# A change to a kernel

A Trainium2 kernel in Tile for eight cores. Each change is traced through the code before it is run; then its result is given, and at the end why.

## The inputs

From the reference program:

~~~python
kernel_name = 'mk_vit_tower_postln_d1_tok_img768_r4_ac5911'
~~~

The reference program's inputs, by name, type and shape, before any split over the cores:

~~~text
x: bfloat16 [32, 64, 64, 3]
L0_tok_W: bfloat16 [768, 192]
L0_tok_b: bfloat16 [192]
L0_tok_pos_emb: bfloat16 [16, 192]
L0_attn_Wq: bfloat16 [192, 192]
L0_attn_bq: bfloat16 [192]
L0_attn_Wk: bfloat16 [192, 192]
L0_attn_bk: bfloat16 [192]
L0_attn_Wv: bfloat16 [192, 192]
L0_attn_bv: bfloat16 [192]
L0_attn_Wout: bfloat16 [192, 192]
L0_attn_bout: bfloat16 [192]
L0_ffn_W1: bfloat16 [8, 192, 768]
L0_ffn_b1: bfloat16 [8, 768]
L0_ffn_W2: bfloat16 [8, 768, 192]
L0_ffn_b2: bfloat16 [8, 192]
L0_ffn_Wr: bfloat16 [192, 8]
L0_ffn_br: bfloat16 [8]
~~~

## The kernel

This version passes the check below.

~~~python
import numpy as np
import concourse.bass as bass
from concourse import mybir
from concourse.libnrt import PhysicalAddress, get_dma_mask_from_physical, logical_to_physical_core_id
BF = mybir.dt.bfloat16
F32 = mybir.dt.float32
AF = mybir.ActivationFunctionType
ALU = mybir.AluOpType
AX = mybir.AxisListType
ALLC = ("core_a", "core_b", "hbm")
GROUPS = [list(range(8))]
BANK = 2048
def input_shard_spec():
    return {
        "x": (None, ("core_a", "core_b"), "hbm", None),
        "L0_tok_pos_emb": (ALLC, None),
        "L0_ffn_W1": (ALLC, None, None),
        "L0_ffn_b1": (ALLC, None),
        "L0_ffn_W2": (ALLC, None, None),
    }
WARM = [18, 0, 4]
def _consts():
    c = np.zeros((128, 18), np.float32)
    p = np.arange(128)
    c[:, 0] = (p // 16) % 2 == 0
    c[:, 1] = (p // 16) % 2 == 1
    c[:, 2:18] = (p[:, None] % 16) == np.arange(16)[None, :]
    return c
def _halves(src, dst):
    mask = get_dma_mask_from_physical(src, dst)
    bits = [e for e in range(16) if mask >> e & 1]
    n = len(bits) // 2
    return [sum(1 << e for e in bits[n * h : n * h + n]) for h in range(2)]
def _gather(cc, arm, outs, src):
    rank = arm.logical % 8
    chip = [
        logical_to_physical_core_id(arm.logical - rank + r, arm.node_id_4, trn_type="TRN2") for r in range(8)
    ]
    to = PhysicalAddress.from_phys(chip[0], node_id=arm.node_id_4)
    n = src.shape[0] // 2
    cc.remote_dma_fused(
        [
            bass.RemoteDMATransfer(
                dma_engine_mask=mask,
                srcs=[src[n * w : n * w + n, :]],
                dsts=[bass.Dst(outs[rank // 4][:, rank % 4, w, :], rid=to.rid, pnc=to.pnc, write_sem=cc.sems[rank // 4].sem)],
            )
            for w, mask in enumerate(_halves(chip[rank], chip[0]))
        ]
    )
    if rank == 0:
        for h in range(2):
            inc = sum(m.bit_count() for c in chip[4 * h : 4 * h + 4] for m in _halves(c, chip[0]))
            cc.wait_inc(cc.sems[h], inc, acquire=[outs[h][:]])
def _bf16(v):
    bits = np.array([v], np.float32).view(np.uint32) & np.uint32(0xFFFF0000)
    return float(bits.view(np.float32)[0])
def kernel(tc, ins, outs):
    nc = tc.nc
    ET = mybir.EngineType
    consts = nc.inline_tensor(_consts(), name="consts")
    with tc.sbuf_pool(name="sb", bufs=1) as sb, tc.psum_pool(name="ps", bufs=1) as ps:
        with tc.manual_schedule(engines={ET.PE, ET.Activation, ET.DVE, ET.Pool}):
            _emit(tc, nc, ins, outs, consts, sb, ps)
def _emit(tc, nc, ins, outs, consts, sb, ps):
    def S(name, shape, dt=BF):
        return sb.tile(shape, dt, name=name)
    def P(name, shape, bank, dt=F32):
        return ps.tile(shape, dt, name=name, offset=bank * BANK)
    cst = S("cst", [128, 18], F32)
    ident = S("ident", [128, 128])
    X = S("X", [128, 4, 2, 48])
    Wtok = S("Wtok", [99, 4, 2, 192])
    xT = S("xT", [99, 2, 4, 64])
    Wnat = [S(f"Wnat{i}", [96, 2, 193 if i == 3 else 192]) for i in range(4)]
    WT = [S(f"WT{i}", [97, 2, 192]) for i in range(4)]
    Wr = S("Wr", [128, 2, 8])
    brr = S("brr", [64, 8])
    W1a = S("W1a", [128, 768])
    W1b = S("W1b", [128, 768])
    b1p = S("b1p", [128, 768])
    ones = S("ones", [128, 512])
    W2 = S("W2", [128, 6, 192])
    b2r = S("b2r", [128, 192])
    names = ["L0_attn_Wk", "L0_attn_Wq", "L0_attn_Wv", "L0_attn_Wout"]
    bnames = ["L0_attn_bk", "L0_attn_bq", "L0_attn_bv", "L0_attn_bout"]
    junk = S("junk", [128, 128])
    nc.vector.memset(junk[:], 0.0)
    nc.scalar.preload_act_table_set("exp_and_friends")
    nc.scalar.copy(b1p[:].rearrange("p (a b) -> p a b", a=6), junk[:].unsqueeze(1).to_broadcast([128, 6, 128]))
    def ldW(i):
        nc.sync.dma_start(out=Wnat[i][:, :, 0:192], in_=ins[names[i]].rearrange("(t p) e -> p t e", p=96))
    nc.sync.dma_start(out=X[:].rearrange("p r w c -> p (r w c)"), in_=ins["x"].rearrange("i (g r) w c -> (i g) (r w c)", g=4))
    ldW(1)
    Wtd = ins["L0_tok_W"].rearrange("(g p r) e -> p g (r e)", g=4, r=2)
    for g in (0, 2):
        nc.sync.dma_start(out=Wtok[0:96, g : g + 2].rearrange("p g r e -> p g (r e)"), in_=Wtd[:, g : g + 2])
    ldW(0)
    ldW(2)
    nc.sync.dma_start(out=cst[:], in_=consts[:, :])
    nc.sync.dma_start(out=WT[0][96:97, 1, :], in_=ins[bnames[0]][:].unsqueeze(0))
    ldW(3)
    nc.sync.dma_start(out=b1p[0:1, :], in_=ins["L0_ffn_b1"][:, :])
    W1d = ins["L0_ffn_W1"][0]
    nc.sync.dma_start(out=W1a[:], in_=W1d[0:128, :])
    nc.sync.dma_start(out=W1b[0:64, :], in_=W1d[128:192, :])
    nc.sync.dma_start(out=W1b[64:128, :], in_=W1d[128:192, :])
    nc.sync.dma_start(out=W2[:], in_=ins["L0_ffn_W2"][0].rearrange("(p k) d -> p k d", k=6))
    C3 = S("C3", [96, 2, 192])
    nc.vector.memset(ident[:], 0.0)
    nc.vector.memset(xT[96:99, 1, 3, :], 1.0)
    nc.gpsimd.dma_start(out=Wtok[96:98, 3, 1, :], in_=ins["L0_tok_pos_emb"][:, :])
    nc.gpsimd.dma_start(out=Wtok[98:99, 3, 1, :], in_=ins["L0_tok_b"][:].unsqueeze(0))
    nc.gpsimd.affine_select(
        out=ident[:], in_=ident[:], compare_op=ALU.not_equal, fill=1.0, base=0, pattern=[[-1, 128]], channel_multiplier=1
    )
    nc.gpsimd.tensor_copy(
        xT[96:98, 1, 3, :].rearrange("p (w i) -> p w i", w=2), ident[96:98, 96:98].unsqueeze(2).to_broadcast([2, 2, 32])
    )
    for i in (1, 2):
        nc.gpsimd.dma_start(out=WT[i][96:97, 1, :], in_=ins[bnames[i]][:].unsqueeze(0))
    hT = S("hT", [97, 2, 64])
    attnT = S("attnT", [97, 2, 64])
    hsA = S("hsA", [128, 64])
    hsB = S("hsB", [128, 64])
    everyA = [S(f"everyA{h}", [128, 8, 32]) for h in range(2)]
    everyB = S("everyB", [128, 8, 64])
    Vx = S("Vx", [128, 6, 4, 17])
    Wx = S("Wx", [128, 320])
    farS = S("farS", [128, 128])
    econst = S("econst", [64, 8], F32)
    dps = [P(f"dp{b}", [128, 128], b) for b in (3, 1, 0, 5)]
    def warm(n, w=0, cols=128):
        for _ in range(n):
            nc.tensor.matmul(dps[w][0:cols], junk[:, 0:cols], junk[:], start=True, stop=True)
    nc.vector.memset(hT[96:97, 1, :], 1.0)
    nc.vector.memset(attnT[96:97, 1, :], 1.0)
    nc.vector.memset(Vx[:], 0.0)
    for g in range(4):
        nc.vector.memset(Vx[32 * g : 32 * g + 32, :, g, 16], 1.0)
    nc.vector.memset(ones[:], 1.0)
    A = S("A", [128, 8, 16])
    nc.vector.memset(A[64:128], 0.0)
    nc.vector.memset(C3[:], -1.0 / 64)
    nc.gpsimd.affine_select(
        out=C3[:], in_=C3[:], compare_op=ALU.not_equal, fill=191.0 / 64, base=0, pattern=[[96, 2], [-1, 192]], channel_multiplier=1
    )
    nc.vector.memset(farS[:], 1e29)
    nc.gpsimd.affine_select(
        out=farS[:], in_=farS[:], compare_op=ALU.not_equal, fill=0.0, base=0, pattern=[[-1, 128]], channel_multiplier=1
    )
    nc.gpsimd.dma_start(
        out=Wnat[3][:, :, 192:193], in_=ins[bnames[3]].rearrange("(t p o) -> p t o", t=2, o=1), allow_slow_non_contiguous=True
    )
    nc.gpsimd.dma_start(out=b2r[:], in_=ins["L0_ffn_b2"][:, :].unsqueeze(1).to_broadcast([8, 16, 192]))
    nc.gpsimd.dma_start(out=Wr[:, 0, :], in_=ins["L0_ffn_Wr"][0:128, :])
    nc.gpsimd.dma_start(out=Wr[0:64, 1, :], in_=ins["L0_ffn_Wr"][128:192, :])
    nc.gpsimd.dma_start(out=brr[:], in_=ins["L0_ffn_br"][:].unsqueeze(0).to_broadcast([64, 8]))
    outr = [S(f"outr{h}", [32, 4, 2, 192]) for h in range(2)]
    for h in range(2):
        nc.gpsimd.memset(outr[h][:], 0.0)
    maskS = cst[0:96, 0:2]
    maskD = cst[0:64, 2:18]
    warm(WARM[0])
    X2 = [S(f"X2{w}", [128, 192]) for w in range(2)]
    xps = [P(f"xps{r}", [96, 2, 128], r, BF) for r in range(2)]
    for w in range(2):
        nc.vector.tensor_copy(X2[w][:].rearrange("p (r c) -> p r c", r=4), X[:, :, w, :])
    for r in range(2):
        for w in range(2):
            for c in range(0, 96, 32):
                nc.tensor.transpose(xps[r][c : c + 32, w, :], X2[w][:, r + 2 * c : r + 2 * c + 63 : 2], ident[:])
    for g in (0, 2):
        for r in range(2):
            src = xps[r][:].rearrange("p w (i g) -> p g w i", g=4)[:, g : g + 2]
            dst = xT[0:96, r, g : g + 2].rearrange("p g (w i) -> p g w i", w=2)
            if r == 1:
                nc.scalar.copy(dst, src)
            else:
                nc.vector.tensor_copy(dst, src)
    epsc = S("epsc", [128, 2])
    nc.vector.memset(epsc[:], 0.0)
    for col, left in enumerate((np.sqrt(192 * 9e-5), np.sqrt(96 * 1e-5))):
        for row in (0, 32, 64):
            part = _bf16(left)
            nc.vector.memset(epsc[row : row + 1, col : col + 1], part)
            left -= part
    nc.vector.memset(Wx[:], 0.0)
    nc.vector.memset(econst[:], float(np.e))
    def wtrans(i, tiles, blocks=((0, 0), (0, 1), (1, 0), (1, 1))):
        for ti, to in blocks:
                for c in range(0, 96, 32):
                    nc.tensor.transpose(
                        tiles(ti, to)[c : c + 32],
                        Wnat[i][:, to, ti * 96 + c : ti * 96 + c + 32],
                        ident[0:96, 0:96],
                    )
    def kk(t):
        return 96 + t
    wq = P("wq", [96, 2, 192], 6, BF)
    wk0 = P("wk0", [96, 192], 5, BF)
    wk1 = [P(f"wk1{i}", [96, 96], (6, 0)[i], BF) for i in range(2)]
    wv = P("wv", [96, 2, 192], 3, BF)
    wo = P("wo", [97, 2, 192], 4)
    wtrans(1, lambda ti, to: wq[:, ti, to * 96 : to * 96 + 96])
    nc.scalar.copy(WT[1][0:96], wq[:])
    hps = [P("hps0", [96, 64], 2), P("hps1", [96, 64], 7)]
    order = [(g, r) for gg in (0, 2) for r in (0, 1) for g in (gg, gg + 1)]
    def emb(t, i):
        g, r = order[i]
        n = 99 if i == 7 else 96
        for c in range(0, 96, 32):
            nc.tensor.matmul(
                hps[t][c : c + 32, :],
                Wtok[0:n, g, r, t * 96 + c : t * 96 + c + 32],
                xT[0:n, r, g, :],
                start=i == 0,
                stop=i == 7,
            )
    for i in (0, 2, 4):
        for t in range(2):
            emb(t, i)
            emb(t, i + 1)
    for i in (6, 7):
        for t in range(2):
            emb(t, i)
    nc.vector.tensor_copy(hT[0:96, 0, :], hps[0][:])
    nc.scalar.copy(hT[0:96, 1, :], hps[1][:])
    wtrans(0, lambda ti, to: wk1[to] if ti else wk0[:, to * 96 : to * 96 + 96])
    nc.scalar.copy(WT[0][0:96, 0], wk0[:])
    for to in range(2):
        nc.vector.tensor_copy(WT[0][0:96, 1, to * 96 : to * 96 + 96], wk1[to][:])
    kps = [P(f"kps{t}", [96, 64], (0, 2)[t]) for t in range(2)]
    qps = [P(f"qps{t}", [96, 64], (1, 4)[t]) for t in range(2)]
    qTm = [S(f"qTm{t}", [96, 2, 64]) for t in range(2)]
    kT = [S(f"kT{t}", [96, 64]) for t in range(2)]
    def proj(i, dst):
        for to in range(2):
            for t in range(2):
                for c in range(0, 96, 32):
                    nc.tensor.matmul(
                        dst[to][c : c + 32],
                        WT[i][0 : kk(t), t, to * 96 + c : to * 96 + c + 32],
                        hT[0 : kk(t), t, :],
                        start=t == 0,
                        stop=t == 1,
                    )
    proj(1, [qps[0][:], qps[1][:]])
    for t in range(2):
        nc.vector.tensor_tensor(
            out=qTm[t][:],
            in0=qps[t][:].unsqueeze(1).to_broadcast([96, 2, 64]),
            in1=maskS.unsqueeze(2).to_broadcast([96, 2, 64]),
            op=ALU.mult,
        )
    wtrans(2, lambda ti, to: wv[:, ti, to * 96 : to * 96 + 96], ((0, 0),))
    proj(0, [kps[0][:], kps[1][:]])
    wtrans(2, lambda ti, to: wv[:, ti, to * 96 : to * 96 + 96], ((0, 1), (1, 0), (1, 1)))
    for t in range(2):
        nc.scalar.copy(kT[t][:], kps[t][:])
    nc.vector.tensor_copy(WT[2][0:96], wv[:])
    def vproj():
        for hh in range(2):
            for t in range(2):
                nc.tensor.matmul(
                    vps[hh][64 * hh : 64 * hh + 64, :],
                    hT[0 : kk(t), t, :],
                    WT[2][0 : kk(t), t, hh * 96 : hh * 96 + 96],
                    start=t == 0,
                    stop=t == 1,
                )
    vps = [P(f"vps{i}", [128, 96], (2, 0)[i]) for i in range(2)]
    rps = P("rps", [64, 193], 3)
    sps = P("sps", [128, 3, 512], 5)
    for hh in range(2):
        for w in range(2):
            g = 2 * hh + w
            for j in range(3):
                for p in range(2):
                    nc.tensor.matmul(
                        sps[32 * g : 32 * g + 32, j, 32 * p : 32 * p + 32],
                        qTm[hh][32 * j : 32 * j + 32, p, 32 * w : 32 * w + 32],
                        kT[hh][32 * j : 32 * j + 32, 32 * w : 32 * w + 32],
                        start=True,
                        stop=True,
                    )
    vproj()
    for t in range(2):
        nc.tensor.matmul(rps[:, 0:192], hT[0:96, t, :], C3[:, t, :], start=t == 0, stop=False)
    nc.tensor.matmul(rps[:, 192:193], ones[:, 0:64], epsc[:, 0:1], start=False, stop=False)
    for ti in range(2):
        for to in range(2):
            nc.tensor.matmul(
                wo[:, ti, :], Wnat[3][:, to, ti * 96 : ti * 96 + 97], C3[:, to, :], start=to == 0, stop=to == 1
            )
    sview = sps[:, :, 0:64].rearrange("p j (s k) -> p s j k", s=2)
    smax = [S(f"smax{i}", [128, 3], F32) for i in range(2)]
    sd = [S(f"sd{i}", [128, 3, 32], F32) for i in range(2)]
    E = [S(f"E{i}", [128, 96]) for i in range(2)]
    PT = [S(f"PT{i}", [128, 96]) for i in range(2)]
    avp = [P(f"avp{i}", [96, 4, 17], i) for i in range(2)]
    rec = [S(f"rec{i}", [96, 4], F32) for i in range(2)]
    an = S("an", [96, 4, 2, 16])
    def vcopy(eng, g):
        eng(Vx[32 * g : 32 * g + 32, :, g, 0:16], vps[g // 2][32 * g : 32 * g + 32, :].rearrange("p (h d) -> p h d", d=16))
    for i in range(2):
        nc.vector.tensor_reduce(out=smax[i][:], in_=sview[:, i], axis=AX.X, op=ALU.max)
    for i in range(2):
        nc.vector.tensor_tensor(
            out=sd[i][:], in0=sview[:, i], in1=smax[i][:].unsqueeze(2).to_broadcast([128, 3, 32]), op=ALU.subtract
        )
    vcopy(nc.scalar.copy, 0)
    vcopy(nc.scalar.copy, 1)
    vcopy(nc.vector.tensor_copy, 3)
    for i in range(2):
        nc.scalar.activation(E[i][:], sd[i][:].rearrange("p j k -> p (j k)"), AF.Exp, scale=0.25)
    vcopy(nc.scalar.copy, 2)
    nc.scalar.copy(WT[3][:], wo[:])
    nc.scalar.preload_act_table_set("abs_reciprocal_sqrt_and_small")
    far = P("far", [128, 128], 2)
    nc.tensor.matmul(far[:], farS[:], ident[:], start=True, stop=True)
    rps2 = P("rps2", [64, 192], 7)
    for t in range(2):
        nc.tensor.matmul(rps2[:], hT[0:96, t, :], C3[:, t, :], start=t == 0, stop=False)
    warm(WARM[1], 1)
    for i in range(2):
        nc.vector.transpose(PT[i][:], E[i][:])
    for i in range(2):
        for j in range(3):
            nc.tensor.matmul(
                avp[i][32 * j : 32 * j + 32], PT[i][:, 32 * j : 32 * j + 32], Vx[:, 2 * j + i, :, :], start=True, stop=True
            )
    fpp = P("fpp", [128, 2, 512], 5)
    fps = [fpp[:, k, :] for k in range(2)] + [P(f"fps{k}", [128, 512], (4, 7, 2, 3)[k - 2])[:] for k in range(2, 6)]
    b1v = b1p[:].rearrange("d (p k) -> d k p", k=6)
    def bias(k):
        nc.tensor.matmul(fps[k], b1v[:, k, :], ones[:], start=True, stop=False)
    bias(0)
    bias(1)
    bias(2)
    for i in range(2):
        nc.vector.reciprocal(rec[i][:], avp[i][:, :, 16])
    for i, lo, hi in ((0, 0, 4), (1, 0, 2), (1, 2, 4)):
        nc.vector.tensor_tensor(
            out=an[:, lo:hi, i, :],
            in0=avp[i][:, lo:hi, 0:16],
            in1=rec[i][:, lo:hi].unsqueeze(2).to_broadcast([96, hi - lo, 16]),
            op=ALU.mult,
        )
    for t in range(2):
        nc.vector.transpose(attnT[0:96, t, :], an[:, 2 * t : 2 * t + 2].rearrange("p g s d -> p (g s d)"))
    for dst in (rps, rps2):
        for t in range(2):
            for c in (0, 32):
                nc.tensor.matmul(
                    dst[c : c + 32, 0:192], attnT[0 : kk(t), t, c : c + 32], WT[3][0 : kk(t), t, :], start=False, stop=t == 1
                )
    dq = P("dq", [128, 128], 1)
    for _ in range(WARM[2]):
        nc.tensor.matmul(dq[:], junk[:], junk[:], start=True, stop=True)
    def meansq(src, nm, scale=1.0):
        sq = S("sq" + nm, src.shape)
        ss = S("ss" + nm, [64, 1], F32)
        nc.scalar.activation(sq[:], src, AF.Square, scale=scale, accum_out=ss[:])
        return ss
    rc = S("rc", [64, 192])
    dg = S("dg", [64, 64])
    ss = meansq(rps[:], "a", 192**-0.5)
    nc.scalar.activation(dg[:], far[0:64, 0:64], AF.Abs_reciprocal_sqrt, bias=ss[:])
    nc.vector.tensor_copy(rc[:], rps2[:])
    tpA = P("tpA", [128, 64], 1)
    tpB = P("tpB", [128, 64], 0)
    nc.tensor.matmul(tpA[:], rc[:, 0:128], dg[:], start=True, stop=True)
    nc.tensor.matmul(tpB[0:64, :], rc[:, 128:192], dg[:], start=True, stop=True)
    nc.tensor.matmul(tpB[64:128, :], rc[:, 128:192], dg[:], start=True, stop=True)
    nc.scalar.copy(hsA[:], tpA[:])
    nc.vector.tensor_copy(hsB[:], tpB[:])
    nc.scalar.preload_act_table_set("gelu_apprx_tanh_and_others")
    with tc.collective(
        replica_groups=GROUPS, shared_outs=[everyA[0][:], everyA[1][:], everyB[:]], sems=3, stream="x"
    ) as cc:
        for i, (e, h) in enumerate(((everyA[0], hsA[:, 0:32]), (everyA[1], hsA[:, 32:64]), (everyB, hsB[:]))):
            inc = cc.remote_dma_broadcast_einops(e[:], h, remote_sem=cc.sems[i], repeat="R p f -> S p R f")
        for i, e in enumerate((everyA[0], everyA[1], everyB)):
            cc.wait_inc(cc.sems[i], inc, acquire=[e[:]])
    w2m = S("w2m", [128, 7], F32)
    W2c = S("W2c", [128, 6, 192])
    b2c = S("b2c", [128, 192])
    nc.vector.reduce_sum(w2m[:, 0:3], W2[:, 0:3], axis=AX.X)
    bias(3)
    lps = P("lps", [64, 8], 1)
    nc.tensor.matmul(lps[:], hsA[:], Wr[:, 0, :], start=True, stop=False)
    nc.tensor.matmul(lps[:], hsB[0:64, :], Wr[0:64, 1, :], start=False, stop=True)
    bias(4)
    bias(5)
    lg = S("lg", [64, 8], F32)
    top = S("top", [64, 8], F32)
    ld = S("ld", [64, 8], F32)
    ee = S("ee", [64, 8], F32)
    esum = S("esum", [64, 1], F32)
    erec = S("erec", [64, 1], F32)
    gm = S("gm", [64, 8], F32)
    nc.vector.tensor_tensor(out=lg[:], in0=lps[:], in1=brr[:], op=ALU.add)
    nc.vector.max(top[:], lg[:])
    nc.vector.tensor_scalar(out=ld[:], in0=lg[:], scalar1=top[:, 0:1], scalar2=None, op0=ALU.subtract)
    nc.gpsimd.tensor_tensor(out=ee[:], in0=econst[:], in1=ld[:], op=ALU.pow)
    nc.vector.reduce_sum(w2m[:, 3:6], W2[:, 3:6], axis=AX.X)
    nc.vector.reduce_sum(w2m[:, 6:7], b2r[:], axis=AX.X)
    nc.vector.tensor_scalar(out=w2m[:], in0=w2m[:], scalar1=1.0 / 192, scalar2=None, op0=ALU.mult)
    for k in range(6):
        nc.vector.tensor_scalar(out=W2c[:, k, :], in0=W2[:, k, :], scalar1=w2m[:, k : k + 1], scalar2=None, op0=ALU.subtract)
    nc.vector.reduce_sum(esum[:], ee[:], axis=AX.X)
    nc.vector.reciprocal(erec[:], esum[:])
    nc.vector.scalar_tensor_tensor(out=gm[:], in0=lg[:], scalar=top[:, 1:2], in1=ee[:], op0=ALU.is_ge, op1=ALU.mult)
    nc.vector.scalar_tensor_tensor(
        out=A[0:64],
        in0=gm[:].unsqueeze(2).to_broadcast([64, 8, 16]),
        scalar=erec[:],
        in1=maskD.unsqueeze(1).to_broadcast([64, 8, 16]),
        op0=ALU.mult,
        op1=ALU.mult,
    )
    nc.vector.tensor_scalar(out=b2c[:], in0=b2r[:], scalar1=w2m[:, 6:7], scalar2=None, op0=ALU.subtract)
    Wf = S("Wf", [128, 64])
    hid = S("hid", [128, 6, 512])
    pieces = ((0, 1), (2,), (3,))
    ysb = [S(f"ysb{i}", [128, len(p), 192]) for i, p in enumerate(pieces)]
    z = [S(f"z{i}", [128, len(p), 192]) for i, p in enumerate(pieces)]
    where = {m: (i, p.index(m)) for i, p in enumerate(pieces) for m in p}
    yps = [P(f"yps{m}", [128, 192], (0, 1, 5)[m])[:] for m in range(3)]
    yps3 = [P(f"yps3{h}", [128, 96], (6, 4)[h]) for h in range(2)]
    W1av = W1a[:].rearrange("d (p k) -> d k p", k=6)
    W1bv = W1b[:].rearrange("d (p k) -> d k p", k=6)
    def tok(k):
        return fps[k].rearrange("p (m s a) -> p s m a", m=4, s=8)
    def passA(k, h):
        nc.tensor.matmul(
            tok(k)[:, :, 2 * h : 2 * h + 2],
            W1av[:, k, :],
            everyA[h][:].rearrange("p s (m a) -> p s m a", m=2),
            start=False,
            stop=k >= 2 and h == 1,
        )
    def passB(pr):
        for i in range(2):
            h = slice(64 * i, 64 * i + 64)
            nc.tensor.matmul(
                tok(2 * pr + i),
                W1bv[h, 2 * pr + i, :],
                everyB[h].rearrange("p s (m a) -> p s m a", m=4),
                start=False,
                stop=pr == 0,
            )
    def gelu(k):
        if k == 0:
            nc.scalar.activation(hid[:, 0:2, :], fpp[:], AF.Gelu_apprx_tanh)
        else:
            nc.scalar.activation(hid[:, k, :], fps[k], AF.Gelu_apprx_tanh)
    def ffn2(k, ms=range(4)):
        for m in ms:
            outs2 = ((yps[m], 0),) if m < 3 else ((yps3[1][:], 96), (yps3[0][:], 0))
            for out, c in outs2:
                nc.tensor.matmul(
                    out, hid[:, k, m * 128 : m * 128 + 128], W2c[:, k, c : c + out.shape[1]], start=k == 0, stop=k == 5
                )
    for h in range(2):
        for k in range(2):
            passA(k, h)
    passB(0)
    gelu(0)
    passB(1)
    passB(2)
    for k in (2, 3, 4):
        passA(k, 0)
        passA(k, 1)
        gelu(k)
    ffn2(0)
    passA(5, 0)
    passA(5, 1)
    gelu(5)
    ffn2(1)
    ffn2(2)
    wps2 = P("wps2", [128, 64], 7)
    nc.tensor.matmul(wps2[:], A[:].rearrange("p r a -> p (r a)"), ident[:, 0:64], start=True, stop=True)
    nc.vector.tensor_copy(Wf[:], wps2[:])
    nc.vector.tensor_copy(
        Wx[:].rearrange("p (m x) -> p m x", m=4)[:, :, 0:16], wps2[:].rearrange("p (m a) -> p m a", m=4)
    )
    ffn2(3, [0])
    ffn2(4, [0])
    ffn2(3, [1])
    for m in range(4):
        for k in ((5,), (4, 5), (3, 4, 5), (3, 4, 5))[m]:
            ffn2(k, [m])
        i, o = where[m]
        if m == 3:
            nc.scalar.copy(ysb[i][:, o, 0:96], yps3[0][:])
            nc.vector.tensor_copy(ysb[i][:, o, 96:192], yps3[1][:])
        elif m == 1:
            nc.scalar.copy(ysb[i][:, o, :], yps[m])
        else:
            nc.vector.tensor_copy(ysb[i][:, o, :], yps[m])
    nc.scalar.preload_act_table_set("abs_reciprocal_sqrt_and_small")
    cps = P("cps", [64, 2, 512], 2)
    def add(lhsT, rhs, **kw):
        for h in range(2):
            nc.tensor.matmul(cps[:, h, 0:96], lhsT, rhs[:, 96 * h : 96 * h + 96], **kw)
    add(dg[:], rc[:], start=True, stop=False)
    for h in range(2):
        nc.tensor.matmul(cps[:, h, 96:97], ones[:, 0:64], epsc[:, 1:2], start=False, stop=False)
    add(Wf[:], b2c[:], start=False, stop=False)
    with tc.collective(replica_groups=GROUPS, shared_outs=[t[:] for t in z], sems=len(pieces), stream="x") as cc:
        for i in range(len(pieces)):
            inc = cc.remote_dma_broadcast_einops(
                z[i][:], ysb[i][:], remote_sem=cc.sems[i], rearrange="R (S a) m c -> S (R a) m c"
            )
        for i in range(len(pieces)):
            cc.wait_inc(cc.sems[i], inc, acquire=[z[i][:]])
    for y in ysb:
        nc.gpsimd.memset(y[0:1, 0, 0:1], 0.0)
    for m in range(4):
        i, o = where[m]
        add(Wx[:, 64 * m : 64 * m + 64], z[i][:, o, :], start=False, stop=m == 3)
    rstd = S("rstd", [64, 1], F32)
    fin = S("fin", [64, 192])
    ss = meansq(cps[:, :, 0:97], "b")
    nc.scalar.activation(rstd[:], ss[:], AF.Abs_reciprocal_sqrt, scale=1.0 / 192)
    nc.vector.tensor_scalar(out=fin[:, 96:192], in0=cps[:, 1, 0:96], scalar1=rstd[:], scalar2=None, op0=ALU.mult)
    nc.scalar.activation(fin[:, 0:96], cps[:, 0, 0:96], AF.Copy, scale=rstd[:])
    with tc.collective(replica_groups=GROUPS, shared_outs=[t[:] for t in outr], sems=2, stream="x") as cc:
        for arm in tc.SwitchCoreId([mybir.EngineType.Pool]):
            _gather(cc, arm, outr, fin)
    for h in range(2):
        nc.sync.dma_start(
            out=outs[0][:, 8 * h : 8 * h + 8, :].rearrange("i n d -> i (n d)"),
            in_=outr[h][:].rearrange("p r w f -> p (r w f)"),
        )
~~~

## The check

Each version is built for the chip and then run in the instruction-level simulator with its race detector on. The run must end, and the outputs must be finite and agree with the reference within bounds. A version can fail by a data race, a semaphore race, a deadlock, NaN or inf, wrong values, a read of memory that it has not written, or a refusal by the build. The simulator fills memory that was never written with NaN and refuses most reads of bytes that still belong to an earlier tile. Tile gives a tile its slot at its first write; tiles of one tag take their slots in the order in which the code first writes them, while other ready work may be reordered; a deadlock over slots is found when the kernel is built.

## Change 1, to the kernel above

~~~diff
--- before.py
+++ after.py
@@ -180,7 +180,7 @@
                 nc.vector.tensor_copy(dst, src)
     epsc = S("epsc", [128, 2])
     nc.vector.memset(epsc[:], 0.0)
-    for col, left in enumerate((np.sqrt(192 * 9e-5), np.sqrt(96 * 1e-5))):
+    for col, left in enumerate((np.sqrt(192 * 9e-5), np.sqrt(192 * 1e-5))):
         for row in (0, 32, 64):
             part = _bf16(left)
             nc.vector.memset(epsc[row : row + 1, col : col + 1], part)
@@ -359,7 +359,7 @@
     for _ in range(WARM[2]):
         nc.tensor.matmul(dq[:], junk[:], junk[:], start=True, stop=True)
     def meansq(src, nm, scale=1.0):
-        sq = S("sq" + nm, src.shape)
+        sq = S("sq" + nm, [64, 193])
         ss = S("ss" + nm, [64, 1], F32)
         nc.scalar.activation(sq[:], src, AF.Square, scale=scale, accum_out=ss[:])
         return ss
@@ -501,14 +501,10 @@
         else:
             nc.vector.tensor_copy(ysb[i][:, o, :], yps[m])
     nc.scalar.preload_act_table_set("abs_reciprocal_sqrt_and_small")
-    cps = P("cps", [64, 2, 512], 2)
-    def add(lhsT, rhs, **kw):
-        for h in range(2):
-            nc.tensor.matmul(cps[:, h, 0:96], lhsT, rhs[:, 96 * h : 96 * h + 96], **kw)
-    add(dg[:], rc[:], start=True, stop=False)
-    for h in range(2):
-        nc.tensor.matmul(cps[:, h, 96:97], ones[:, 0:64], epsc[:, 1:2], start=False, stop=False)
-    add(Wf[:], b2c[:], start=False, stop=False)
+    cps = P("cps", [64, 193], 7)
+    nc.tensor.matmul(cps[:, 0:192], dg[:], rc[:], start=True, stop=False)
+    nc.tensor.matmul(cps[:, 192:193], ones[:, 0:64], epsc[:, 1:2], start=False, stop=False)
+    nc.tensor.matmul(cps[:, 0:192], Wf[:], b2c[:], start=False, stop=False)
     with tc.collective(replica_groups=GROUPS, shared_outs=[t[:] for t in z], sems=len(pieces), stream="x") as cc:
         for i in range(len(pieces)):
             inc = cc.remote_dma_broadcast_einops(
@@ -520,13 +516,15 @@
         nc.gpsimd.memset(y[0:1, 0, 0:1], 0.0)
     for m in range(4):
         i, o = where[m]
-        add(Wx[:, 64 * m : 64 * m + 64], z[i][:, o, :], start=False, stop=m == 3)
+        nc.tensor.matmul(cps[:, 0:192], Wx[:, 64 * m : 64 * m + 64], z[i][:, o, :], start=False, stop=m == 3)
     rstd = S("rstd", [64, 1], F32)
     fin = S("fin", [64, 192])
-    ss = meansq(cps[:, :, 0:97], "b")
+    ss = meansq(cps[:], "b")
     nc.scalar.activation(rstd[:], ss[:], AF.Abs_reciprocal_sqrt, scale=1.0 / 192)
-    nc.vector.tensor_scalar(out=fin[:, 96:192], in0=cps[:, 1, 0:96], scalar1=rstd[:], scalar2=None, op0=ALU.mult)
-    nc.scalar.activation(fin[:, 0:96], cps[:, 0, 0:96], AF.Copy, scale=rstd[:])
+    cent = S("cent", [64, 112])
+    nc.vector.tensor_copy(cent[:], cps[:, 80:192])
+    nc.vector.tensor_scalar(out=fin[:, 80:192], in0=cent[:], scalar1=rstd[:], scalar2=None, op0=ALU.mult)
+    nc.scalar.activation(fin[:, 0:80], cps[:, 0:80], AF.Copy, scale=rstd[:])
     with tc.collective(replica_groups=GROUPS, shared_outs=[t[:] for t in outr], sems=2, stream="x") as cc:
         for arm in tc.SwitchCoreId([mybir.EngineType.Pool]):
             _gather(cc, arm, outr, fin)
~~~

### Trace

1. The hunks, in order.
 - `epsc` loop: the column 1 value becomes `np.sqrt(192 * 1e-5)`. Touches `epsc[row, 1]`, rows 0, 32, 64.
 - `meansq`: the scratch tile gets the fixed shape `[64, 193]`, used as `sqa` and `sqb`.
 - `cps`: from `[64, 2, 512]` at bank 2 (banks 2 and 3) to `[64, 193]` at bank 7. The helper `add` goes; single 192-column matmuls and one eps column 192 replace it.
 - The accumulation over `z`: one 192-column matmul per m.
 - The tail: `meansq(cps[:], "b")`, a new SBUF tile `cent` `[64, 112]` in bf16, a DVE copy from `cps[:, 80:192]`, a DVE multiply into `fin[:, 80:192]`, and an ACT copy from `cps[:, 0:80]` into `fin[:, 0:80]`.

2. Epsilon. Formerly two columns (index 96 of each half) held sqrt(96e-5) each, so the squares added 2 × 96e-5 = 192e-5. Now one column holds sqrt(192e-5), whose square is 192e-5. The later `scale=1.0 / 192` gives 1e-5 either way. The three bf16 parts in rows 0, 32, 64 are summed by `ones[:, 0:64]` over K=128; the other rows are zero from `nc.vector.memset(epsc[:], 0.0)`. The values agree.

3. Scratch shape. `meansq(rps[:], "a", ...)` has `rps` of `[64, 193]`, so `sqa` is the same tile as before. `cps[:]` is `[64, 193]`, so `sqb` matches its input. Per partition `sqb` goes from 388 to 386 bytes. The accumulator `ss` stays F32.

4. Who holds bank 7 before `cps`? In code order: `hps1`, the third bank of `sps` (5, 6, 7), `rps2`, `fps[3]` (tuple `(4, 7, 2, 3)` at k=3), then `wps2`. `cps` takes 193 × 4 = 772 bytes, inside the 2048-byte bank. Question: could the first write of `cps` hit live data? `fps[3]` is last read by `gelu(3)`, and `wps2`, a later tile on the same bank, is already gated on that. `wps2` is read only by the two DVE copies into `Wf` and `Wx`, both written in the code ahead of the `cps` matmul, so the release of `wps2` waits on them and Tile holds the first `cps` write for that release. Neither copy depends on `cps`, so no cycle arises.

5. Are other live tiles in bank 7 at that time? `yps` sit in banks 0, 1, 5 and `yps3` in 6 and 4. `fpp` covers 5 and 6 only. Banks 2 and 3, given up here, are wanted by no later tile. Nothing else claims bank 7.

6. Written bits. The first matmul `cps[:, 0:192], dg[:], rc[:], start=True` clears the bits of bank 7 over partitions 0 to 63 and overwrites columns 0 to 191. The eps matmul has `start=False` on column 192: the bit there is clear, so it overwrites. The Trainium skill's PSUM page states this: a matmul without the first flag overwrites where the bit is clear and adds where it is set. That first flag covers the same two quadrants as all later writes, M being 64 throughout. `Wf` × `b2c` then adds to 0:192, as do m = 0, 1, 2 and 3, the last with `stop=True`. No second `start=True` follows in the bank, so no partial sum is lost.
 Column 192 never receives `stop=True`. The stop flag has no effect on the data by the same page, so the column holds its value.

7. Matmul operands. `dg` is `[64, 64]`, `rc` `[64, 192]`: K=64, N=192. `Wf` `[128, 64]` with `b2c` `[128, 192]`; `Wx[:, 64m:64m+64]` with `z[i][:, o, :]` `[128, 192]`. At m=0 it is `z[0][:, 0]`, at m=1 `z[0][:, 1]`, at m=3 `z[2][:, 0]`. All N ≤ 512, in one bank, bf16 operands, F32 output. The K=64 matmul starts at row 0 and the K=128 ones use every row, so they share row groups 0 and 1 instead of sitting in disjoint row tiles; the row-tile collision does not apply. Joining the two halves changes no sum. No call to `add` is left behind.

8. The collision question. `cps` now lies in one bank, and both ACT and DVE read it: `Square` on ACT over `cps[:]`, `tensor_copy(cent[:], cps[:, 80:192])` on DVE, and the ACT `Copy` of `cps[:, 0:80]`. The old layout put the two final reads in separate banks. The PSUM page says ACT and DVE reads of one bank × quadrant at once collide, disjoint columns included. Can they overlap here?
 All three reads go through the one tile `cps`, and Tile serializes a same-bank pair of two engines within a tensor, reads included. So the DVE copy waits for `Square`, and the ACT `Copy` waits for the DVE copy. `rstd` between them reads only `ss` in SBUF. `cent` exists so that the DVE read of PSUM does not have to wait for `rstd`.

9. Does that ordering loop? ACT order: `Square`, `rstd`, `Copy`. DVE order: copy to `cent`, multiply. Edges: `Square` → copy to `cent` → ACT `Copy`; `rstd` → multiply. Every edge goes forward in code order, and the fixed schedule of ACT and DVE keeps that order. There is no cycle.

10. The new tile `cent`. It is written in full, 112 columns × 64 partitions, before its only read. The multiply that follows on DVE reads what the preceding DVE op wrote; the Vector page warns that the queue alone does not make this safe, but Tile tracks the RAW on `cent` and supplies the wait. `scalar1=rstd[:]` is an F32 `[64, 1]` pointer. Both SBUF inputs start at partition 0. PSUM to SBUF with a cast to bf16 is legal for DVE. Growth in SBUF is about 224 bytes per partition before padding, with the large tiles (`hid` 6144, `W2` 2304) far from 208 KiB.

11. Coverage and accuracy. `fin[:, 0:80]` and `fin[:, 80:192]` together are 192 columns with no gap and no overlap, and column 192 of `cps` is kept out of `fin`. One more bf16 rounding, of relative size about 2^-9, falls on columns 80 to 191; `fin` is bf16 anyway, as are `rc`, `hid`, `ysb` and `z` upstream. The bounds themselves are not printed, but an added rounding of that size is on the scale of those already made. `Copy` with a pointer scale remains an ACT form used before.

12. The gather. `_gather` reads `fin` after both writers, through tracked accesses on the same tile. The semaphore counts, `outr`, and both final DMAs are untouched, and no wait was removed with the deleted lines.

13. Weighing. The riskiest new access is the DVE read of `cps[:, 80:192]` beside the ACT reads in bank 7; it closes by Tile's same-bank serialization within a tensor. Next is the reuse of bank 7 after `wps2`, closed by the copies to `Wf` and `Wx` that precede it. The single eps column matches arithmetically. The extra rounding of `cent` is the small remaining doubt. The forecast is that the version passes.

Verdict before the run: it passes the check (chance of passing: 90 in 100).

### Result

The version passed the check.

## Why change 1 passed

A near version read memory that it had not written, or went out of bounds:

~~~text
concourse.bass_interp.WorkerFailure: Worker process crashed during simulation: 1 (exit code 1), 2 (exit code 1), 3 (exit code 1), 4 (exit code 1), 7 (exit code 1)
Worker 1 raised RuntimeError: Attempt to read data for sbuf tensor fin_644 (id: 84) accessed memory that's partially uninitialized
(The other workers' errors are in this exception's `raised`, and on stderr.)
~~~

From that version to this one (the hunks that bear on the fault; 3 others are left out):

~~~diff
--- before.py
+++ after.py
@@ -521,12 +517,13 @@
     for m in range(4):
         i, o = where[m]
-        add(Wx[:, 64 * m : 64 * m + 64], z[i][:, o, :], start=False, stop=m == 3)
+        nc.tensor.matmul(cps[:, 0:192], Wx[:, 64 * m : 64 * m + 64], z[i][:, o, :], start=False, stop=m == 3)
     rstd = S("rstd", [64, 1], F32)
     fin = S("fin", [64, 192])
-    fin2 = S("fin2", [64, 96])
-    ss = meansq(cps[:, :, 0:97], "b")
+    ss = meansq(cps[:], "b")
     nc.scalar.activation(rstd[:], ss[:], AF.Abs_reciprocal_sqrt, scale=1.0 / 192)
-    nc.vector.tensor_scalar(out=fin2[:], in0=cps[:, 1, 0:96], scalar1=rstd[:], scalar2=None, op0=ALU.mult)
-    nc.scalar.activation(fin[:, 0:96], cps[:, 0, 0:96], AF.Copy, scale=rstd[:])
+    cent = S("cent", [64, 112])
+    nc.vector.tensor_copy(cent[:], cps[:, 80:192])
+    nc.vector.tensor_scalar(out=fin[:, 80:192], in0=cent[:], scalar1=rstd[:], scalar2=None, op0=ALU.mult)
+    nc.scalar.activation(fin[:, 0:80], cps[:, 0:80], AF.Copy, scale=rstd[:])
     with tc.collective(replica_groups=GROUPS, shared_outs=[t[:] for t in outr], sems=2, stream="x") as cc:
         for arm in tc.SwitchCoreId([mybir.EngineType.Pool]):
~~~

The place most easily broken is the split of `fin`. `_gather` sends `srcs=[src[n * w : n * w + n, :]]` with n = 32, so every core reads all 64 rows and all 192 columns of `fin`. The change moves the split from 96 to 80. DVE writes `fin[:, 80:192]` from the 112 columns of `cent`, and ACT writes `fin[:, 0:80]`. Together they make 192 columns, with no gap and no overlap.

The near version wrote its right half to `fin2[:]` and only `fin[:, 0:96]` to `fin`, so columns 96 to 191 had no writer. Its message, "Attempt to read data for sbuf tensor fin_644 ... partially uninitialized", fits that; the reading instruction is not named and is likely the gather. The kernel before the change was protected by writing `fin[:, 96:192]`. The rule, that a read may not touch memory never written, comes from the stated check and the message.

The move to one bank is covered too. One `start=True` matmul opens `cps`, and the epsilon matmul finds its bit clear and overwrites, as the Trainium skill's PSUM page states. `wps2` in bank 7 is read out into `Wf` and `Wx` in the code before `cps` is written.

The trace in hindsight. The forecast was right. Step 11 decided it: 80 + 112 = 192 columns, all written under the name that `_gather` reads, as step 12 notes. The recounts hold: 2 × 96e-5 = 192e-5, 193 × 4 = 772 bytes, 388 to 386 bytes for `sqb`, 224 bytes for `cent`. Step 11's accuracy view rested on bounds that are not printed. The pass settles that the extra rounding in `cent` fits them, and that the simulator found no conflict in bank 7; a run on a chip is not run.

To carry over. When a change moves the column split of a result tile or renames one half, check that the writes to the very tile the transfer reads add up to its full width.
